# Gated recurrence block with layer norms and ternary-weight two-layer MLP

A Trainium2 kernel in raw Bass for eight cores, and a series of changes to it. Each change is traced through the code, then its result is given.

The kernel normalizes rows of `x`, transposes them by DMA into two alternating buffers `xnT`, and multiplies each 256-row chunk by `W` in `gemm1`. ACT applies the sigmoid and tanh, DVE runs the recurrence in `scan`, PE transposes the hidden tiles back, and the `Back` steps add the residual and prepare the rows for the MLP. Between these steps the generators `prep_fc` and `prep_pj` reduce the MLP weights to ternary fp8 tiles, which the later fc and projection phases multiply, in large part by a seven-product block scheme. Each engine has a `Line` that records its instructions in program order. Cross-engine and DMA dependencies are kept by explicit semaphore marks passed to `wait`, with tables such as `free`, `hT_free` and `xnT_free` holding the marks that release a buffer.

## The inputs

The reference program's inputs, by name, type and shape, before any split over the cores:

~~~text
L0_attn_x: float32 [16, 2048, 2048]
L0_attn_W: float32 [4096, 2048]
L0_attn_b: float32 [4096]
L0_ffn_w_fc: float32 [5120, 2048]
L0_ffn_w_proj: float32 [2048, 5120]
~~~

## The kernel

This version passes the check below. Parts that the changes do not touch are left out, as marked.

~~~python
import contextlib
import numpy as np
import concourse.bass as bass
import concourse.mybir as mybir
from concourse.bass_utils import run_bass_kernel_spmd
F32 = mybir.dt.float32
BF16 = mybir.dt.bfloat16
FP8 = mybir.dt.float8e4
AF = mybir.ActivationFunctionType
ALU = mybir.AluOpType
AX = mybir.AxisListType
T, C, D, H = 4096, 2048, 4096, 5120
SEQ = 2048
EPS = 1e-5
P = 128
KC = C // P
NP = C // P
CHA = 256
NA = T // CHA
TA = CHA // P
CHF = 512
NF = T // CHF
TF = CHF // P
HT = H // P
NCB = C // 512
HG = 2
NW = 5
NST = 4
NPC = 5
HH = HT // 2
NS = 14
NZ = 7
QDT = FP8
class Line:
    def __init__(self, sem):
        self.sem, self.n, self.todo, self.seen = sem, 0, [], {}
    def wait(self, *marks):
        for m in marks:
            if m is None:
                continue
            if isinstance(m, list):
                self.wait(*m)
                continue
            sem, v = m
            if self.seen.get(sem.name, 0) >= v:
                continue
            self.seen[sem.name] = v
            self.todo.append(lambda e, sem=sem, v=v: e.wait_ge(sem, v))
    def do(self, f, *marks):
        self.wait(*marks)
        self.n += 1
        sem = self.sem
        self.todo.append(lambda e: f(e).then_inc(sem, 1))
        return (sem, self.n)
    def quiet(self, f, *marks):
        self.wait(*marks)
        self.todo.append(f)
    def dma(self, slot, f, *marks):
        self.wait(*marks)
        slot.n += 16
        sem, n = slot.sem, slot.n
        self.todo.append(lambda e: f(e).then_inc(sem, 16))
        return (sem, n)
    def play(self, e):
        for f in self.todo:
            f(e)
class Slot:
    def __init__(self, sem):
        self.sem, self.n = sem, 0
class op:
    @staticmethod
    def activation(*a, **k):
        return lambda e: e.activation(*a, **k)
    @staticmethod
    def bn_aggr(*a, **k):
        return lambda e: e.bn_aggr(*a, **k)
    @staticmethod
    def bn_stats(*a, **k):
        return lambda e: e.bn_stats(*a, **k)
    @staticmethod
    def copy(*a, **k):
        return lambda e: e.copy(*a, **k)
    @staticmethod
    def dma_start(*a, **k):
        return lambda e: e.dma_start(*a, **k)
    @staticmethod
    def matmul(*a, **k):
        return lambda e: e.matmul(*a, **k)
    @staticmethod
    def memset(*a, **k):
        return lambda e: e.memset(*a, **k)
    @staticmethod
    def scalar_tensor_tensor(*a, **k):
        return lambda e: e.scalar_tensor_tensor(*a, **k)
    @staticmethod
    def tensor_copy(*a, **k):
        return lambda e: e.tensor_copy(*a, **k)
    @staticmethod
    def tensor_reduce(*a, **k):
        return lambda e: e.tensor_reduce(*a, **k)
    @staticmethod
    def tensor_scalar(*a, **k):
        return lambda e: e.tensor_scalar(*a, **k)
    @staticmethod
    def tensor_tensor(*a, **k):
        return lambda e: e.tensor_tensor(*a, **k)
    @staticmethod
    def tensor_tensor_scan(*a, **k):
        return lambda e: e.tensor_tensor_scan(*a, **k)
    @staticmethod
    def transpose(*a, **k):
        return lambda e: e.transpose(*a, **k)
def build_program():
    nc = bass.Bass("TRN2", target_bir_lowering=False)
    x_d = nc.dram_tensor("x", [T // P, P, C], F32, kind="ExternalInput").ap()
    w_d = nc.dram_tensor("W", [NP, 2, 2, P, 8 * P], F32, kind="ExternalInput").ap()
    bT_d = nc.dram_tensor("bT", [P, D // P], F32, kind="ExternalInput").ap()
    wfc_d = nc.dram_tensor("wfc", [HT, 2, P, 8 * P], F32, kind="ExternalInput").ap()
    wpj_d = nc.dram_tensor("wpj", [2, HH, 2, P, 2 * 512], F32, kind="ExternalInput").ap()
    id32_d = nc.dram_tensor("id32", [P, P], F32, kind="ExternalInput").ap()
    out_d = nc.dram_tensor("out", [T // P, P, C], F32, kind="ExternalOutput").ap()
    x1_d = nc.dram_tensor("x1_s", [T // P, P, C], F32).ap()
    qfc_d = nc.dram_tensor("qfc_s", [HT, P, KC * P], QDT).ap()
    xh_d = nc.dram_tensor("xh_s", [T // P, P, C], BF16).ap()
    w7_d = nc.dram_tensor("w7_s", [7, P, 2, HH, 512], QDT).ap()
    h_d = nc.dram_tensor("h_s", [T // P, P, HT * P], BF16).ap()
    est = contextlib.ExitStack()
    sem = lambda n: est.enter_context(nc.semaphore(n))
    slots = lambda n, k: [Slot(sem(f"{n}{i}")) for i in range(k)]
    with est:
        PE, DVE, ACT, POOL, SP = (Line(sem("s_" + n)) for n in ("pe", "dve", "act", "pool", "sp"))
        def sb(stack, n, s, d):
            return stack.enter_context(nc.sbuf_tensor(n, s, d))
# ... lines 134 to 136 left out
        def columns(name, names, w):
            t = sb(est, name, [P, w * len(names)], F32)
            return {n: t[:, w * i:w * i + w] for i, n in enumerate(names)}
# ... lines 140 to 165 left out
        NX = 7
# ... lines 167 to 175 left out
        psA = [est.enter_context(nc.psum_tensor(f"psA{i}", [P, 512], F32)) for i in range(4)]
        psB = est.enter_context(nc.psum_tensor("psB", [P, 2048], F32))
# ... lines 178 to 183 left out
        NHT = 21
# ... lines 185 to 223 left out
        d_xh = slots("d_xh", 1)[0]
        d_end = slots("d_end", 4)
        d_w = slots("d_slab", NW)
        d_xin = slots("d_xin", 1)[0]
# ... lines 228 to 231 left out
        d_q7 = slots("d_q7", 2)
        d_q = slots("d_q", 3)
        d_wq = slots("d_wq", 10)
        d_wp = slots("d_wp", 7)
        d_hs = slots("d_hs", NST)
        d_pc = slots("d_pc", NPC)
        SP.dma(d_c, op.dma_start(out=bT[:, :], in_=bT_d[:, :]))
        t_const = SP.dma(d_c, op.dma_start(out=id32[:, :], in_=id32_d[:, :]))
        t_half = DVE.do(op.memset(mhalf[:, :], -0.5))
        ring = {"at": 0, "of": 4}
# ... lines 242 to 244 left out
        def next_bank():
            n = ring["at"] % ring["of"]
            ring["at"] += 1
            return ("AB"[n // 4], n % 4), (bankA + bankB)[n]
# ... lines 249 to 251 left out
        xn1T_free = [None, None]
        free = {"xin": None, "xn": None, "nm1": None, "rs1": None, "rs2": None,
                "xn3": None, "nm3": None, "mv1": None, "mv3": None, "xr": None, "rs4": None, "sc4": None, "bs4": None}
        def scaling(n, st, src, t_in):
            mv, ve, rs, nm = sm[f"mv{n}"], s1[f"ve{n}"], s1[f"rs{n}"], s1[f"nm{n}"]
            for j in range(4):
                t = DVE.do(op.bn_stats(st[:, 6 * j:6 * j + 6], src[:, 512 * j:512 * j + 512]), t_in)
            t = DVE.do(op.bn_aggr(mv, st[:, :]), t, free[f"mv{n}"])
            DVE.do(op.tensor_scalar(out=ve, in0=mv[:, 1:2], scalar1=EPS, scalar2=None, op0=ALU.add), t)
            t = DVE.do(op.tensor_scalar(out=mv[:, 0:1], in0=mv[:, 0:1], scalar1=-1.0, scalar2=None, op0=ALU.mult), t)
            t = POOL.do(op.tensor_tensor(out=rs, in0=ve, in1=mhalf[:, :], op=ALU.pow), t, t_half, free[f"nm{n}"])
            t = POOL.do(op.tensor_tensor(out=nm, in0=mv[:, 0:1], in1=rs, op=ALU.mult), t)
            free[f"mv{n}"] = t
            return t
        def ln_stats(src, t_in):
            return scaling(1, st1, src, t_in)
        def ln_norm(src, t, out=None, *marks):
            free["nm1"] = t = ACT.do(op.activation(
                out=(xn if out is None else out)[:, :], in_=src[:, :], func=AF.Identity,
                bias=s1["nm1"], scale=s1["rs1"]), t, free["xn"] if out is None else None, *marks)
            return t
        def ln_transpose(n, t, src=None):
            k, tt = divmod(n, TA)
            t = SP.dma(d_tr[k % 2] if src is None else d_xb[1], op.dma_start(
                out=xnT[k % 2][:, :, tt * P:(tt + 1) * P], in_=(xn if src is None else src)[:, :], transpose=True),
                t, xnT_free[k % 2])
            if src is None:
                free["xn"] = t
            xnT_mark[k].append(t)
            return t
        def ln_load(n):
            return SP.dma(d_xin, op.dma_start(out=xin[:, :], in_=x_d[n]), free["xin"])
        def rows():
            t_in = ln_load(3 * TA)
            yield
            for n in range(3 * TA, T // P):
                t = ln_stats(xin, t_in)
                yield
                t = ln_norm(xin, t)
                free["xin"] = t
                yield
                ln_transpose(n, t)
                yield
                if n + 1 < T // P:
                    t_in = ln_load(n + 1)
                yield
        xh_mark = {}
        def x3_load(q, tiles=range(TF)):
            for tt in tiles:
                n = q * TF + tt
                xn1T_mark[q].append(SP.dma(d_tr[q % 2], op.dma_start(
                    out=xn1T[q % 2][:, :, tt * P:(tt + 1) * P], in_=xh_d[n], transpose=True),
                    xh_mark[n], xn1T_free[q % 2]))
        qfc_mark = {}
        stage = [s[:, :] for s in slab] + [xr[:, 0:1024], xr[:, 1024:2048]]
        slab_free = [None] * NW
        q_free = [None] * 3
        nslab = [0]
        def slab_load(src, n=3):
            i = nslab[0] % n
            nslab[0] += 1
            t = SP.dma(d_w[i], op.dma_start(out=stage[i], in_=src), slab_free[i])
            return i, t
        acc_free, acc_end = [None], [None]
        phase = [""]
        half = [False]
        def abs_pass(srcs):
            phase[0] = "abs"
            ahead = []
            for n in range(len(srcs)):
                while len(ahead) < min(3, len(srcs) - n):
                    ahead.append(slab_load(srcs[n + len(ahead)]))
                i, t = ahead.pop(0)
                acc_end[0] = slab_free[i] = ACT.do(op.activation(out=stage[i], in_=stage[i], func=AF.Abs,
                                                    accum_out=acc[:, n:n + 1]), t, acc_free[0])
                yield
        def tern_pass(srcs, thr, dst, marks):
            phase[0] = "tern"
            ahead = []
            def lower(n, i, t):
                return ACT.do(op.activation(out=qst[n % 3][:, :], in_=stage[i], func=AF.Sign, scale=1.0 - 2.0 ** -24,
                                            bias=thr, saturate=False), t, q_free[n % 3])
            def store(n, t):
                q_free[n % 3] = marks[n] = POOL.dma(d_q[n % 3], op.dma_start(out=dst(n), in_=qst[n % 3][:, :]), t)
            done = None
            for n in range(len(srcs)):
                while len(ahead) < min(3, len(srcs) - n):
                    ahead.append(slab_load(srcs[n + len(ahead)]))
                i, t = ahead.pop(0)
                k = n % 3
                if done is not None:
                    store(n - 1, done)
                t = lower(n, i, t)
                half[0] = True
                yield
                half[0] = False
                slab_free[i] = done = DVE.do(op.scalar_tensor_tensor(
                    out=qst[k][:, :], in0=stage[i], scalar=thr, in1=qst[k][:, :],
                    op0=ALU.is_gt, op1=ALU.min, saturate=False), t)
                yield
            store(len(srcs) - 1, done)
        def mean_abs(n, am, thr, nthr):
            t = DVE.do(op.tensor_reduce(out=amc["red"][:, :], in_=acc[:, 0:n], axis=AX.X, op=ALU.add),
                       acc_end[0])
            acc_free[0] = t
            ones = stage[0][:, 0:P]
            t = DVE.do(op.memset(ones, 1.0), slab_free[0])
            yield
            yield
            yield
            key, bank = next_bank()
            slab_free[0] = t = PE.do(op.matmul(bank[:, 0:1], ones, amc["red"][:, :], start=True, stop=True),
                                     t, bank_free[key])
            yield
            t = DVE.do(op.tensor_scalar(out=amc[am][:, :], in0=bank[:, 0:1], scalar1=1.0 / (H * C),
                                        scalar2=EPS, op0=ALU.mult, op1=ALU.max), t)
            bank_free[key] = t
# ... lines 369 to 374 left out
        def prep_fc():
            fcs = [wfc_d[ht, k] for ht in range(HT) for k in range(2)]
            yield from abs_pass(fcs)
            yield from mean_abs(80, "am_fc", "thr_fc", "nthr_fc")
            yield from tern_pass(fcs, amc["thr_fc"][:, :],
                                 lambda n: qfc_d[n // 2][:, (n % 2) * 1024:(n % 2 + 1) * 1024], qfc_mark)
        q7_free = [[], []]
        q7_done = []
        def prep_pj(start):
            pjs = [wpj_d[c, g, s] for c in range(2) for g in range(HH) for s in range(2)]
            yield from abs_pass(pjs)
            yield from mean_abs(80, "am_pj", "thr_pj", "nthr_pj")
            t = DVE.do(op.tensor_scalar(out=amc["amsq_pj"][:, :], in0=amc["am_pj"][:, :],
                                        scalar1=amc["am_pj"][:, :], scalar2=None, op0=ALU.mult))
# ... lines 389 to 392 left out
            def q4_half(n):
                return q4[(n // 2) % 2][:, 2 * (n % 2):2 * (n % 2) + 2, :].rearrange("p a n -> p (a n)")
            def lower(n, i, t):
                return ACT.do(op.activation(out=q4_half(n), in_=stage[i], func=AF.Sign, scale=1.0 - 2.0 ** -24,
                                            bias=amc["thr_pj"][:, :], saturate=False), t, *q7_free[(n // 2) % 2])
            def store(u, t):
                k, c, g = u % 2, u // HH, u % HH
                SP.dma(d_q7[k], op.dma_start(out=w7_d[0:2, :, c, g, :].rearrange("a p n -> p a n"),
                                             in_=q4[k][:, 0::3, :]), t)
                q7_free[k] = [SP.dma(d_q7[k], op.dma_start(
                    out=w7_d[2:7, :, c, g, :].rearrange("a p n -> p a n"), in_=q5[k][:, :, :]), t)]
            done = low = None
            for n in range(len(pjs)):
# ... lines 406 to 411 left out
                k, h = (n // 2) % 2, n % 2
                dst = q4_half(n)
                if low is None:
                    low = lower(n, i, t)
                t = DVE.do(op.scalar_tensor_tensor(
                    out=dst, in0=stage[i], scalar=amc["thr_pj"][:, :], in1=dst,
                    op0=ALU.is_gt, op1=ALU.min, saturate=False), low)
                slab_free[i] = t
                half[0] = True
                yield
                half[0] = False
                if h == 1:
# ... lines 424 to 429 left out
                if ahead:
                    low = lower(n + 1, *ahead[0])
                yield
            store(2 * HH - 1, done)
            q7_done.extend(q7_free[0] + q7_free[1])
        w_mark = {}
        w_todo = [(j, r, k) for j in range(NP) for r in range(2) for k in range(2)]
        w_ahead = []
        def w_prefetch(n, depth):
            while len(w_ahead) < min(depth, len(w_todo) - n):
                a = w_todo[n + len(w_ahead)]
                w_ahead.append(slab_load(w_d[a[0], a[1], a[2]], NW))
        def w_load():
            for n, (j, r, k) in enumerate(w_todo):
                w_prefetch(n, NW)
                i, t = w_ahead.pop(0)
                dst = wt[:, j, r, k * 1024:(k + 1) * 1024]
                if r == 0:
                    t = DVE.do(op.tensor_copy(out=dst, in_=stage[i]), t)
                else:
                    t = ACT.do(op.copy(out=dst, in_=stage[i]), t)
                slab_free[i] = t
                w_mark[j, r, k] = t
                if k == 1:
                    yield
        hT_mark = {}
        hT_free = [None] * (NHT + NX)
        gt_free = [None, None]
        gt_at, ngt = {}, [0]
        def hid(k, j):
            n = k * NP + j
            if n < 3:
                return NHT + n
            if NP - 4 <= n < NP:
                return NHT + 3 + n - (NP - 4)
            return n - 3 if n < NP else (n - NX) % NHT
        def hT(k, j, a, b):
            i = hid(k, j)
            return hTr[:, i, a:b] if i < NHT else hTx[:, i - NHT, a:b]
        def gemm1(k, j):
            key, bank = next_bank()
            PE.wait(bank_free[key], *xnT_mark[k])
            for role in range(2):
                if k == 0:
                    PE.wait(w_mark[j, role, 0], w_mark[j, role, 1])
                for ct in range(KC):
                    f = op.matmul(
                        bank[:, role * CHA:(role + 1) * CHA], wt[:, j, role, ct * P:(ct + 1) * P],
                        xnT[k % 2][:, ct, :], start=(ct == 0), stop=(ct == KC - 1))
                    if role == 1 and ct == KC - 1:
                        t = PE.do(f)
                    else:
                        PE.quiet(f)
            wt_read[j] = t
            if j == NP - 1:
                xnT_free[k % 2] = t
            return key, bank, t
        def scan(k, j, key, bank, t):
            n, i = ngt[0] % 2, hid(k, j)
            ngt[0] += 1
            if k % (SEQ // CHA) == 0:
                init, t0 = 0.0, None
            else:
                init, t0 = hT(k - 1, j, CHA - 1, CHA), hT_mark[k - 1, j]
            ACT.do(op.activation(out=gt[n][:, :], in_=bank[:, 0:CHA], func=AF.Sigmoid,
                                 bias=bT[:, j:j + 1]), t, t_const, gt_free[n])
            t = ACT.do(op.activation(out=hT(k, j, 0, CHA), in_=bank[:, CHA:2 * CHA], func=AF.Tanh,
                                     bias=bT[:, NP + j:NP + j + 1]), hT_free[i])
            bank_free[key] = t
            t = DVE.do(op.tensor_tensor_scan(
                out=hT(k, j, 0, CHA), data0=gt[n][:, :], data1=hT(k, j, 0, CHA), initial=init,
                op0=ALU.mult, op1=ALU.add), t, t0)
            gt_free[n] = t
            hT_mark[k, j] = t
        t_trans = {}
        def trans(k, tt, pairs):
            for j in pairs:
                i = hid(k, j)
                PE.wait(hT_mark[k, j], *(bank_free["B", b] for b in range(4)), t_const)
                t = PE.do(op.transpose(
                    psB[:, j * P:(j + 1) * P], hT(k, j, tt * P, (tt + 1) * P), id32[:, :]))
                t_trans[k, tt] = t
                if tt == TA - 1:
                    hT_free[i] = t
        class Back:
            def __init__(self, k):
                self.k, self.t, self.buf, self.t_x = k, {}, {}, {}
            def x(self, tt):
                row = self.k * TA + tt
                other = self.k == 0 and tt == 1
                self.buf[tt] = xr2 if other else xr
                before = slab_free[0:2] if other else [free["xr"], slab_free[3], slab_free[4]]
                self.t_x[tt] = POOL.dma(d_xr[other], op.dma_start(out=self.buf[tt][:, :], in_=x_d[row]), *before)
            def s(self, tt):
                for j in range(4):
                    tb = DVE.do(op.bn_stats(st2[:, 6 * j:6 * j + 6], psB[:, 512 * j:512 * j + 512]),
                                t_trans[self.k, tt])
                t = DVE.do(op.bn_aggr(sm["mv2"][:, :], st2[:, :]), tb)
                t = DVE.do(op.tensor_scalar(out=s1["ve2"][:, :], in0=sm["mv2"][:, 1:2], scalar1=EPS,
                                            scalar2=None, op0=ALU.add), t)
                self.t[tt] = POOL.do(op.tensor_tensor(out=s1["rs2"][:, :], in0=s1["ve2"][:, :], in1=mhalf[:, :],
                                                      op=ALU.pow), t, t_half, free["rs2"])
            def t_(self, tt):
                buf = self.buf[tt]
                row = self.k * TA + tt
                self.tn = DVE.do(op.scalar_tensor_tensor(
                    out=nm2[:, row:row + 1], in0=sm["mv2"][:, 0:1], scalar=-1.0, in1=s1["rs2"][:, :],
# ... lines 537 to 540 left out
                for b in range(4):
                    bank_free["B", b] = t
                free["rs2"] = self.t[tt] = t
                x1_mark[row] = POOL.dma(d_st[buf is xr2], op.dma_start(out=x1_d[row], in_=buf[:, :]), t)
            def s3(self, tt):
                self.t[tt] = scaling(3, st2, self.buf[tt], self.t[tt])
            def n3(self, tt):
                row, buf = self.k * TA + tt, self.buf[tt]
                t = ACT.do(op.activation(out=xn3[:, :], in_=buf[:, :], func=AF.Identity,
                                         bias=s1["nm3"][:, :], scale=s1["rs3"][:, :]),
                           self.t[tt], free["xn3"])
                free["nm3"] = t
                free["xn3"] = xh_mark[row] = POOL.dma(d_xh, op.dma_start(out=xh_d[row], in_=xn3[:, :]), t)
                if buf is xr2:
                    slab_free[0] = slab_free[1] = [x1_mark[row], t]
                else:
                    free["xr"] = [x1_mark[row], t]
# ... lines 558 to 564 left out
        def wq_load(g):
            wq_mark[g] = SP.dma(
                d_wq[g], op.dma_start(out=wq[:, 4 * g:4 * g + 4, :], in_=qfc_d[4 * g:4 * g + 4].rearrange("a p c -> p a c")),
                wt_read[4 + g], *(qfc_mark[8 * g + m] for m in range(8)))
        def z_next():
            i = nz[0] % NZ
            nz[0] += 1
            return i
        def hst_next():
            i = nhst[0] % NST
            nhst[0] += 1
            return i
        def hst_of(q, i):
            return (hst_b if q else hst_a)[i]
        def h_store(q, i, ht, t):
            m = POOL.dma(d_hs[i], op.dma_start(
                out=h_d[q * TF:(q + 1) * TF, :, ht * P:(ht + HG) * P].rearrange("a p c -> p a c"),
                in_=hst_of(q, i)[:, :, :, :].rearrange("p a s b -> p a (s b)")), t)
            hst_free[i] = [m]
            h_mark[q].append(m)
# ... lines 585 to 610 left out
        def wq_of(g, r, c):
            return wq[:, g + HH * (r - 1), (c - 1) * K2 * P:c * K2 * P]
        def wx_make(g, *marks):
            DVE.wait(wq_mark[g // 4], wq_mark[(g + HH) // 4], *marks)
            for n, (a, b) in enumerate((((1, 1), (2, 2)), ((1, 1), (1, 2)), ((2, 1), (2, 2)))):
                t = DVE.do(op.tensor_tensor(out=wx[g][:, n, :], in0=wq_of(g, *a), in1=wq_of(g, *b), op=ALU.add,
                                            saturate=False))
            wx_mark[g] = t
        def wx_place(g):
            DVE.do(op.tensor_tensor(out=wq_of(g, 1, 2), in0=wq_of(g, 1, 2), in1=wq_of(g, 2, 2), op=ALU.subtract,
                                    saturate=False), wx_mark[g], fc_read[g + HH])
            wx_mark[g] = DVE.do(op.tensor_tensor(out=wq_of(g, 2, 1), in0=wq_of(g, 1, 1), in1=wq_of(g, 2, 1),
                                                 op=ALU.subtract, saturate=False))
        def w_operand(g, m, ct):
            c = slice(ct * P, (ct + 1) * P)
            if m in (1, 5, 2):
                return wx[g][:, {1: 0, 5: 1, 2: 2}[m], c]
            return wq_of(g, *{3: (1, 1), 4: (2, 2), 7: (1, 2), 6: (2, 1)}[m])[:, c]
        def b_of(x, r, c):
            return x[:, (r - 1) * K2:r * K2, (c - 1) * T2:c * T2]
        t_mark = {}
        def t_make(q):
            x, o = xn1T[q % 2], xn1T[(q + 1) % 2]
            at["t"] = {3: b_of(o, 1, 1), 1: b_of(o, 1, 2), 7: b_of(o, 2, 1), 4: b_of(o, 2, 2), 6: tx[:, :, :],
                       5: b_of(x, 2, 2), 2: b_of(x, 1, 1)}
            DVE.wait(fc_read[HT - 1], st_end[0], *xn1T_mark[q])
            for m, a, b, o in ((3, (1, 2), (2, 2), ALU.subtract), (1, (1, 1), (2, 2), ALU.add),
                               (7, (2, 1), (2, 2), ALU.add), (4, (2, 1), (1, 1), ALU.subtract),
                               (6, (1, 1), (1, 2), ALU.add)):
                t_mark[q, m] = DVE.do(op.tensor_tensor(out=at["t"][m], in0=b_of(x, *a), in1=b_of(x, *b), op=o))
        def seven(q, g):
# ... lines 642 to 644 left out
            def put(r, c, bank, t):
                zi[r, c] = z = z_next()
                zm[r, c] = ACT.do(op.copy(out=zb[z][:, :], in_=bank), t, z_free[z])
                return zm[r, c]
            def add(r, c, bank, t, how="add"):
                z = zb[zi[r, c]][:, :]
                a, b, o = {"add": (z, bank, ALU.add), "sub": (z, bank, ALU.subtract), "rsub": (bank, z, ALU.subtract)}[how]
                zm[r, c] = DVE.do(op.tensor_tensor(out=z, in0=a, in1=b, op=o), t, zm[r, c])
                return zm[r, c]
# ... lines 654 to 664 left out
            for m in (5, 2, 3, 1, 7, 4, 6):
                key, bank = next_bank()
                PE.wait(bank_free[key], t_mark.get((q, m)), wx_mark[g], wx_mark[g + 1])
                for s in range(2):
                    for ct in range(K2):
# ... lines 670 to 700 left out
        NPR = T // P // 2
# ... lines 702 to 708 left out
        st4_free = [None, None]
        def w7_load(m, *marks):
            for c in range(2):
                w7_mark[m] = SP.dma(d_wp[m - 1], op.dma_start(out=w7[m, c][:, :, :], in_=w7_d[W7_AT[m]][:, c]),
                                    *marks, *q7_done)
        def a_load(p, r, c):
            i, marks = pc_free.pop(0)
            t = 2 * p + r - 1
            a_at[p, r, c] = i
            a_mark[p, r, c] = SP.dma(d_pc[i], op.dma_start(
                out=pc[i][:, :, :], in_=h_d[t][:, (c - 1) * HH * P:c * HH * P].rearrange("p (a b) -> p a b", a=HH)),
                *marks, *h_mark[t // TF])
        def a_of(p, rc):
            return pc[a_at[p, rc // 10, rc % 10]]
        def a_sum(p, m, a, b, o):
            i = nsum[0] % 2
            nsum[0] += 1
            t = DVE.do(op.tensor_tensor(out=hsum[i][:, :, :], in0=a_of(p, a)[:, :, :], in1=a_of(p, b)[:, :, :], op=o),
                       a_mark[p, a // 10, a % 10], a_mark[p, b // 10, b % 10], *s_free[i])
            s_mark[p, m] = (i, t)
            return t
        def product(p, m, use):
# ... lines 731 to 739 left out
            for c in range(2):
                key, bank = next_bank()
                PE.wait(bank_free[key])
                for ht in range(HH):
                    f = op.matmul(bank, lhs[:, ht, :], w7[m, c][:, ht, :], start=(ht == 0), stop=(ht == HH - 1))
                    if ht == HH - 1:
                        t = PE.do(f)
                    else:
                        PE.quiet(f)
                bank_free[key] = use(c, bank, t)
# ... lines 750 to 753 left out
        def y_at(r, h, c):
            return y[r - 1][:, ((h - 1) * 2 + c) * 512:((h - 1) * 2 + c + 1) * 512]
        def y_set(r, h, c, bank, t):
            y_mark[r, h, c] = ACT.do(op.copy(out=y_at(r, h, c), in_=bank), t, *y_free[r - 1])
            return y_mark[r, h, c]
        def y_add(r, h, c, bank, t, how="add", last=False):
            a, b, o = {"add": (bank, y_at(r, h, c), ALU.add), "sub": (y_at(r, h, c), bank, ALU.subtract),
                       "rsub": (bank, y_at(r, h, c), ALU.subtract)}[how]
            m = DVE.do(op.tensor_tensor(out=y_at(r, h, c), in0=a, in1=b, op=o), t, y_mark[r, h, c])
            y_mark[r, h, c] = m
            if last:
                n = (h - 1) * 2 + c
                y_mark[r, h, c] = DVE.do(op.bn_stats(st4[r - 1][:, 6 * n:6 * n + 6], y_at(r, h, c)), m, st4_free[r - 1])
            return m
        def use3(c, bank, t):
            y_set(1, 2, c, bank, t)
            return y_set(2, 2, c, bank, t)
        def use1(c, bank, t):
            m = y_set(1, 1, c, bank, t)
            DVE.wait(m)
            return y_add(2, 2, c, bank, t)
        def use5(c, bank, t):
            y_add(1, 2, c, bank, t, last=True)
            return y_add(1, 1, c, bank, t, "sub")
        def use7(c, bank, t):
            return y_add(1, 1, c, bank, t)
        def use4(c, bank, t):
            m = y_set(2, 1, c, bank, t)
            DVE.wait(m)
            return y_add(1, 1, c, bank, t, "sub", last=True)
        def use2(c, bank, t):
            y_add(2, 1, c, bank, t, "rsub", last=True)
            return y_add(2, 2, c, bank, t, "sub")
        def use6(c, bank, t):
            return y_add(2, 2, c, bank, t, last=True)
        def xb_load(t):
            for i in range(2):
                k = nxb[0] % 2
                nxb[0] += 1
                xb_mark[t, i] = SP.dma(d_xb[k], op.dma_start(out=xb[k][:, :], in_=x1_d[t][:, i * 1024:(i + 1) * 1024]),
                                       xb_free[k], x1_mark[t])
        def ln4(t, r, pieces):
            m = DVE.do(op.bn_aggr(sm["mv4"][:, :], st4[r - 1][:, :]), *(y_mark[r, h, c] for h in (1, 2) for c in (0, 1)),
                       free["bs4"])
            st4_free[r - 1] = m
            m = DVE.do(op.tensor_scalar(out=s1["ve4"][:, :], in0=sm["mv4"][:, 1:2],
                                        scalar1=amc["amsq_pj"][:, :], scalar2=EPS,
                                        op0=ALU.mult, op1=ALU.add), m)
            m = POOL.do(op.tensor_tensor(out=s1["rs4"][:, :], in0=s1["ve4"][:, :], in1=mhalf[:, :],
                                         op=ALU.pow), m, t_half, free["rs4"])
            m = DVE.do(op.tensor_scalar(out=s1["sc4"][:, :], in0=s1["rs4"][:, :],
                                        scalar1=amc["am_pj"][:, :], scalar2=None, op0=ALU.mult), m, free["sc4"])
            free["rs4"] = m
            mb = DVE.do(op.scalar_tensor_tensor(
                out=s1["bs4"][:, :], in0=sm["mv4"][:, 0:1], scalar=-1.0, in1=s1["sc4"][:, :],
                op0=ALU.mult, op1=ALU.mult), m, free["bs4"])
            mb = DVE.do(op.tensor_tensor(out=s1["bs4"][:, :], in0=s1["bs4"][:, :], in1=nm2[:, t:t + 1], op=ALU.add), mb)
            w = 1024 // pieces
            for i in range(2):
                x = xb[i]
                for j in range(pieces):
                    c = slice(j * w, (j + 1) * w)
                    cy = slice(i * 1024 + j * w, i * 1024 + (j + 1) * w)
                    m = ACT.do(op.activation(out=x[:, c], in_=x[:, c], func=AF.Identity,
                                             bias=s1["bs4"][:, :]), mb, xb_mark[t, i])
                    free["bs4"] = m
                    m = DVE.do(op.scalar_tensor_tensor(
                        out=x[:, c], in0=y[r - 1][:, cy], scalar=s1["sc4"][:, :], in1=x[:, c],
                        op0=ALU.mult, op1=ALU.add), m)
                    free["sc4"] = m
                    if pieces == 2:
                        SP.dma(d_end[2 * i + j], op.dma_start(out=out_d[t][:, cy], in_=x[:, c]), m)
                        continue
                    xb_free[i] = POOL.dma(d_st[i], op.dma_start(out=out_d[t][:, cy], in_=x[:, c]), m)
            y_free[r - 1] = [m]
        def pair(p):
            nxt = p + 1 < NPR
            m3 = product(p, 3, use3)
            if nxt:
                a_load(p + 1, 1, 1)
            a_sum(p, 5, 11, 12, ALU.add)
            product(p, 1, use1)
            xb_load(2 * p)
            t = a_sum(p, 7, 12, 22, ALU.subtract)
            pc_free.append((a_at[p, 1, 2], [t]))
            product(p, 5, use5)
            if nxt:
                a_load(p + 1, 2, 2)
            t2 = a_sum(p, 2, 21, 22, ALU.add)
            product(p, 7, use7)
            t = a_sum(p, 6, 21, 11, ALU.subtract)
            pc_free.append((a_at[p, 1, 1], [t, m3]))
            pc_free.append((a_at[p, 2, 1], [t]))
            m4 = product(p, 4, use4)
            pc_free.append((a_at[p, 2, 2], [m4, t2]))
            ln4(2 * p, 1, 1)
            if nxt:
                a_load(p + 1, 1, 2)
                a_load(p + 1, 2, 1)
            product(p, 2, use2)
            xb_load(2 * p + 1)
            if nxt:
                a_sum(p + 1, 1, 11, 22, ALU.add)
            product(p, 6, use6)
            ln4(2 * p + 1, 2, 1 if nxt else 2)
        def step(g, n=1):
            for _ in range(n):
                if g is None or next(g, "end") == "end":
                    return
        def drain(g):
            for _ in g:
                pass
        PREP = prep_fc()
        owed = [0.0]
        def prep_steps(g, rate):
            owed[0] += rate
            while owed[0] >= 1.0:
                owed[0] -= 1.0
                step(g)
        t_a = SP.dma(d_xin, op.dma_start(out=xin[:, :], in_=x_d[0]))
        t_b = SP.dma(d_xb[0], op.dma_start(out=xs[:, :], in_=x_d[1]))
        w_prefetch(0, NW)
        wl = w_load()
        t_a = ln_stats(xin, t_a)
        step(wl)
        free["xin"] = t_a = ln_norm(xin, t_a)
        ln_transpose(0, t_a)
        t_a = ln_load(2)
        t_b = ln_stats(xs, t_b)
        step(wl)
        t_b = ln_norm(xs, t_b, xn3)
        t_3 = ln_transpose(1, t_b, xn3)
        t_b = SP.dma(d_xb[0], op.dma_start(out=xs[:, :], in_=x_d[3]), t_b)
        step(wl)
        t_a = ln_stats(xin, t_a)
        free["xin"] = t_a = ln_norm(xin, t_a)
        ln_transpose(2, t_a)
        step(wl)
        t_b = ln_stats(xs, t_b)
        t_b = ln_norm(xs, t_b, xn3, t_3)
        hT_free[13:NHT] = [t_b] * (NHT - 13)
        hT_free[NHT + 3:] = [ln_transpose(3, t_b, xn3)] * 4
        ROWS = rows()
        BACK = {3: "s0", 4: "t0", 5: "q0", 7: "n0", 8: "x1 s1", 11: "t1", 12: "q1", 14: "n1"}
        def back_do(back, parts):
            for p in parts.split():
                part = {"x": back.x, "s": back.s, "t": back.t_, "q": back.s3, "n": back.n3}[p[0]]
                part(int(p[1]))
        def back_slot(back, j):
            if j < 3:
                trans(back.k, 0, [12 + j])
            back_do(back, BACK.get(j, ""))
        def back_late(back, j):
            if j == 2:
                trans(back.k, 0, [15])
            if j == 6:
                trans(back.k, 1, range(NP))
        AHEAD = 12
        for j in range(NP):
            step(wl, 2)
            if j >= 13:
                trans(0, 0, range(11) if j == 13 else [j - 3])
            scan(0, j, *gemm1(0, j))
            if j >= NP - AHEAD:
                scan(1, j - (NP - AHEAD), *gemm1(1, j - (NP - AHEAD)))
            if j == 4:
                t_a = ln_load(4)
            if j == 7:
                free["xin"] = t_a = ln_norm(xin, ln_stats(xin, t_a))
            if j == 8:
                t_b = ln_load(5)
            if j == 13:
                t_b = ln_stats(xin, t_b)
            if j == 15:
                ln_transpose(4, t_a)
        back = Back(0)
        late = []
        for j in range(AHEAD, NP):
            n = j - AHEAD
            if n == 0:
                free["xin"] = t_b = ln_norm(xin, t_b)
            if n == 1:
                ln_transpose(5, t_b)
            if n == 2:
                step(ROWS)
            if n == 0:
                trans(0, 0, [13, 14, 15])
            back_do(back, {0: "x0 x1", 1: "s0", 2: "t0", 3: "q0 s1"}[n])
            late.append((j, gemm1(1, j)))
            if n == 2:
                trans(0, 1, range(NP))
                free["xn3"] = t_trans[0, 1]
            if n >= 2:
                for m, g in late:
                    scan(1, m, *g)
                late = []
        q_free = [t_trans[0, 1]] * 3
        for k in range(2, NA):
            last = k == NA - 1
            for j in range(NP):
                if k == 2 and j < 3:
                    if j == 0:
                        first, back = back, Back(1)
                        free["xn3"] = [t_trans[0, 1], hT_mark[1, NP - 1]]
                        back_do(first, "t1 n0")
                    if j == 1:
                        back_do(first, "q1")
                        back_do(back, "x0")
                    if j == 2:
                        back_do(first, "n1")
                        trans(1, 0, range(15))
                else:
                    back_slot(back, j)
                if j >= 14:
                    trans(k, 0, {14: range(10), 15: (10, 11)}[j])
                if last:
                    if j == 4:
                        xn1T_free[0] = wt_read[1]
                        x3_load(0)
                elif j in (0, 2, 3, 4, 7, 9, 10, 11):
                    step(ROWS)
                twice = phase[0] == "tern" and j in (6, 9)
                if phase[0] != "tern":
                    step(PREP, (k, j) > (2, 1))
                elif j in (1, 2, 6, 9, 10, 13, 14, 15):
                    step(PREP)
                if last and j in (11, 13):
                    wq_load((j - 11) // 2)
                g = gemm1(k, j)
                back_late(back, j)
                if j == 5:
                    wait5 = g
                else:
                    if j == 6:
                        scan(k, 5, *wait5)
                    scan(k, j, *g)
                if half[0]:
                    step(PREP)
                if twice:
                    step(PREP, 2)
            back = Back(k)
            back_do(back, "x0")
        drain(PREP)
        xn1T_free[1] = wt_read[NP - 1]
        PREP2 = prep_pj(wt_read[NP - 1])
        def prep_two(rate):
            prep_steps(PREP2, rate)
            if half[0]:
                step(PREP2)
        for ht in range(HT):
            if ht < NP:
                back_slot(back, ht)
                if ht == NP - 1:
                    a_end = (PE.sem, PE.n), (DVE.sem, DVE.n), (ACT.sem, ACT.n), *q_free
            if ht in (15, 21, 27, 33):
                x3_load(1, [(ht - 15) // 6])
# ... lines 1010 to 1018 left out
        q7_free[0] = q7_free[1] = [m for f in hst_free for m in f]
        hst_free = [[free["xr"]] + f for f in hst_free]
        ring["of"], ring["at"] = 8, 0
        plain = list(range(NS, HH)) + list(range(HH + NS, HT))
        FIRST = 2
        for q in range(1, NF):
# ... lines 1025 to 1033 left out
            for g in range(0, NS, 2):
                for n, _ in enumerate(seven(q, g)):
                    if not last and n < 6:
                        prep_two(0.34 if phase[0] == "abs" else 0.28)
            xn1T_free[(q + 1) % 2] = st_end[0]
            if last:
# ... lines 1040 to 1068 left out
        for s in d_end:
            SP.wait((s.sem, s.n))
        for s in d_st:
            SP.wait((s.sem, s.n))
            POOL.wait((s.sem, s.n))
        with nc.Block() as block:
            @block.sync
            def _(e):
                SP.play(e)
            @block.tensor
            def _(e):
                PE.play(e)
            @block.vector
            def _(e):
                DVE.play(e)
            @block.scalar
            def _(e):
                ACT.play(e)
            @block.gpsimd
            def _(e):
                POOL.play(e)
# ... lines 1090 to 1108 left out
~~~

## The check

Each version is built for the chip and then run in the instruction-level simulator with its race detector on. The run must end, and the outputs must be finite and agree with the reference within bounds. A version can fail by a data race (a PSUM bank conflict among them), a semaphore race, a deadlock, NaN or inf, wrong values, a read of memory that it has not written, or a refusal by the build. The simulator fills memory that was never written with NaN and refuses most reads of bytes that still belong to an earlier tile.

## Change 1, to the kernel above

~~~diff
--- before.py
+++ after.py
@@ -282,18 +282,18 @@
         def ln_load(n):
             return SP.dma(d_xin, op.dma_start(out=xin[:, :], in_=x_d[n]), free["xin"])
         def rows():
-            t_in = ln_load(3 * TA)
+            t_in = ln_load(TA)
             yield
-            for n in range(3 * TA, T // P):
+            for n in range(TA, T // P):
                 t = ln_stats(xin, t_in)
                 yield
                 t = ln_norm(xin, t)
                 free["xin"] = t
                 yield
-                ln_transpose(n, t)
-                yield
                 if n + 1 < T // P:
                     t_in = ln_load(n + 1)
+                yield
+                ln_transpose(n, t)
                 yield
         xh_mark = {}
         def x3_load(q, tiles=range(TF)):
~~~

The change starts the `rows` generator at row `TA` in place of row `3 * TA`, and issues each next `ln_load` one step before the current row's `ln_transpose`. Two things are to be checked: whether every `ln_transpose` of a chunk is in `xnT_mark[k]` before `gemm1(k, 0)` takes its waits, and whether each write into `xnT[k % 2]` follows the last matmul that reads its earlier contents.

`ln_transpose` files its mark by `k, tt = divmod(n, TA)` and `xnT_mark[k].append(t)`, with `TA` = 2. The hand-written calls for rows 0 to 5 mark chunks 0, 1 and 2. `ROWS` takes one step in the second loop, the load of row 2, and eight steps at k = 2. Four steps make a row, so rows 2 and 3 are processed again, and row 3's transpose at j == 11 goes into `xnT_mark[1]`. When `gemm1(3, 0)` reaches `PE.wait(bank_free[key], *xnT_mark[k])`, no transpose has been filed under chunk 3.

The repeated transposes wait on `xnT_free[1]`, set by `gemm1(1, NP - 1)` in the second loop, so these writes follow the earlier reads of `xnT[1]`.

`gemm1(3, 0)` reads that same buffer. Row 3's mark is also in `free["xn"]`, but the ACT wait on it belongs to row 4's normalization at k = 3, j == 2, which is queued later. PE can read `xnT[1]` while row 3's transpose is still writing it: a data race.

Verdict: it fails with a data race.

Result: the version failed with a data race.

~~~text
RaceCondition: Single-core race (core 0)
READ(xnT1) without proper synchronization with prior op WRITE(xnT1) that updates d_tr1 to 48, but this READ only waited on d_tr1 >= 32. The prior op is SDMA packets on HWDGE queue of SP (qSPDynamicHW) engines 0,1,2,3,4,5,6,7,8,9,10,11,12,13,14,15 (#93 on engine 0).
Prior Instruction I-215 :  SP DmaTransposeAnt out=[dt.bfloat16@xnT1_set+128:[[4096, 128], [256, 16], [1, 128]]] in=[dt.bfloat16@xn_set:[[2048, 128], [1, 2048]]] tile_src_rows=16 tile_src_cols=128  update:S[d_tr1]+=16
Current Instruction I-3193 :  PE Matmult out=[dt.float32@psA0_set:[[512, 128], [1, 256]]] in=[dt.bfloat16@xnT1_set:[[4096, 128], [1, 256]], dt.bfloat16@wt_set:[[65536, 128], [1, 128]]] start_tensor_calc=True stop_tensor_calc=False tile_size=(128, 128) tile_position=(0, 0) 
~~~

## Change 2, to the kernel above

~~~diff
--- before.py
+++ after.py
@@ -332,7 +332,7 @@
                 return ACT.do(op.activation(out=qst[n % 3][:, :], in_=stage[i], func=AF.Sign, scale=1.0 - 2.0 ** -24,
                                             bias=thr, saturate=False), t, q_free[n % 3])
             def store(n, t):
-                q_free[n % 3] = marks[n] = POOL.dma(d_q[n % 3], op.dma_start(out=dst(n), in_=qst[n % 3][:, :]), t)
+                q_free[n % 3] = marks[n] = ACT.dma(d_q[n % 3], op.dma_start(out=dst(n), in_=qst[n % 3][:, :]), t)
             done = None
             for n in range(len(srcs)):
                 while len(ahead) < min(3, len(srcs) - n):
@@ -954,7 +954,6 @@
                 if k == 2 and j < 3:
                     if j == 0:
                         first, back = back, Back(1)
-                        free["xn3"] = [t_trans[0, 1], hT_mark[1, NP - 1]]
                         back_do(first, "t1 n0")
                     if j == 1:
                         back_do(first, "q1")
~~~

The change issues the `qst` stores of `tern_pass` from ACT in place of POOL, and removes the assignment of `free["xn3"]` at `k == 2`, `j == 0`. Two things are to be checked: whether ACT's wait for `done` before each store never depends on later ACT work, and whether `n3` writes `xn3` only after every scan and transpose has read the bytes it covers.

`store(n - 1, done)` waits on DVE's `scalar_tensor_tensor` of tile n - 1, and that instruction waits on `lower` of tile n - 1, which ACT received one trip earlier. The wait reaches back only, so the stores cannot block ACT for good.

`hid(0, 15)` is `NHT + 6`, slot 6 of `hTx`. The line `hT_free[NHT + 3:] = [ln_transpose(3, t_b, xn3)] * 4` ties slots 3 to 6 to `xn3`: four tiles of 256 fp32 are 4096 bytes, as are 2048 bf16. `scan(1, 15)` takes `hT(k - 1, j, CHA - 1, CHA)` as `init`, so DVE reads the last column of slot 6.

`n3(0)` runs at k = 2, j == 0 and waits on `self.t[0]`, set by "q0" before `scan(1, 15)` is issued, and on `free["xn3"]`, now only `t_trans[0, 1]` from n == 2. On ACT it stands behind that scan's tanh, but the DVE scan also starts only after the tanh. Both are then free to run, and ACT can overwrite the initial column before DVE reads it.

Verdict: it fails with a data race.

Result: the version failed with a data race.

~~~text
RaceCondition: Single-core race (core 0)
READ(hTx) without proper synchronization with prior op WRITE(xn3) which is Activation instruction #103, but this READ is only synchronized with Activation instructions through #102.
Prior Instruction I-28028 : ACT Activation out=[dt.bfloat16@xn3_set:[[2048, 128], [1, 2048]]] in=[dt.float32@xr_set:[[2048, 128], [1, 2048]], dt.float32@s1_set+7:[[12, 128], [1, 1]], dt.float32@s1_set+6:[[12, 128], [1, 1]], 0] func=ActivationFunctionType.Identity  update:S[s_act]++1
[cut]
~~~

## Change 3, to the kernel above

~~~diff
--- before.py
+++ after.py
@@ -332,7 +332,7 @@
                 return ACT.do(op.activation(out=qst[n % 3][:, :], in_=stage[i], func=AF.Sign, scale=1.0 - 2.0 ** -24,
                                             bias=thr, saturate=False), t, q_free[n % 3])
             def store(n, t):
-                q_free[n % 3] = marks[n] = POOL.dma(d_q[n % 3], op.dma_start(out=dst(n), in_=qst[n % 3][:, :]), t)
+                q_free[n % 3] = marks[n] = ACT.dma(d_q[n % 3], op.dma_start(out=dst(n), in_=qst[n % 3][:, :]), t)
             done = None
             for n in range(len(srcs)):
                 while len(ahead) < min(3, len(srcs) - n):
@@ -458,11 +458,7 @@
         gt_at, ngt = {}, [0]
         def hid(k, j):
             n = k * NP + j
-            if n < 3:
-                return NHT + n
-            if NP - 4 <= n < NP:
-                return NHT + 3 + n - (NP - 4)
-            return n - 3 if n < NP else (n - NX) % NHT
+            return NHT + n if n < NX else (n - NX) % NHT
         def hT(k, j, a, b):
             i = hid(k, j)
             return hTr[:, i, a:b] if i < NHT else hTx[:, i - NHT, a:b]
@@ -821,9 +817,6 @@
                         out=x[:, c], in0=y[r - 1][:, cy], scalar=s1["sc4"][:, :], in1=x[:, c],
                         op0=ALU.mult, op1=ALU.add), m)
                     free["sc4"] = m
-                    if pieces == 2:
-                        SP.dma(d_end[2 * i + j], op.dma_start(out=out_d[t][:, cy], in_=x[:, c]), m)
-                        continue
                     xb_free[i] = POOL.dma(d_st[i], op.dma_start(out=out_d[t][:, cy], in_=x[:, c]), m)
             y_free[r - 1] = [m]
         def pair(p):
~~~

The change issues the `qst` stores from ACT, maps the first `NX` hidden tiles to `hTx` in `hid`, and sends the last row's pieces out through POOL on `d_st`. Two things are to be checked: whether each slot that `hid` names is written only after its earlier contents have been read, and whether the closing waits on `d_st` cover every output store.

Tiles 0 to 6 now map to `hTx`, tile n from 7 on to `(n - NX) % NHT`. `hTx` slots 3 to 6 take (0, 3) to (0, 6), and their tanh waits on `hT_free[i]`, row 3's transpose out of `xn3`. `n3` later waits on `[t_trans[0, 1], hT_mark[1, NP - 1]]`, which follows both transposes and the scans of chunk 1. `hTr` slots 0 to 3 hold (0, 7) to (0, 10) and are rewritten by scans (1, 12) to (1, 15), issued after `trans(0, 1, range(NP))` has set `hT_free`. The scan that reads a tile's last column comes more than two scans before its slot is reused, and `gt_free[n]` over two buffers makes ACT wait for it. Tiles from 16 on keep their slots.

The last row's four pieces go out as two POOL stores per `d_st[i]`, each raising `s.n` by 16, from disjoint 512-column slices. The closing waits use the final `s.n`, so they cover all stores. `d_end` stays at 0, and `self.seen.get(sem.name, 0) >= v` skips that wait. Each `qst` store on ACT waits on `done`, which rests on `lower` of the same tile, already ahead on ACT, and `lower` still waits on `q_free[n % 3]` before it rewrites a tile.

Verdict: it passes the check.

Result: the version passed the check.

## Change 4, to the kernel above

~~~diff
--- before.py
+++ after.py
@@ -282,9 +282,9 @@
         def ln_load(n):
             return SP.dma(d_xin, op.dma_start(out=xin[:, :], in_=x_d[n]), free["xin"])
         def rows():
-            t_in = ln_load(3 * TA)
+            t_in = ln_load(2 * TA)
             yield
-            for n in range(3 * TA, T // P):
+            for n in range(2 * TA, T // P):
                 t = ln_stats(xin, t_in)
                 yield
                 t = ln_norm(xin, t)
@@ -332,7 +332,7 @@
                 return ACT.do(op.activation(out=qst[n % 3][:, :], in_=stage[i], func=AF.Sign, scale=1.0 - 2.0 ** -24,
                                             bias=thr, saturate=False), t, q_free[n % 3])
             def store(n, t):
-                q_free[n % 3] = marks[n] = POOL.dma(d_q[n % 3], op.dma_start(out=dst(n), in_=qst[n % 3][:, :]), t)
+                q_free[n % 3] = marks[n] = ACT.dma(d_q[n % 3], op.dma_start(out=dst(n), in_=qst[n % 3][:, :]), t)
             done = None
             for n in range(len(srcs)):
                 while len(ahead) < min(3, len(srcs) - n):
~~~

The change starts the `rows` generator at row `2 * TA` in place of row `3 * TA`, and issues the `qst` stores of `tern_pass` from ACT in place of POOL. Two things are to be checked: whether `qst[n % 3]` is rewritten only after its store has completed, and whether `xnT_mark[k]` holds both transposes of chunk `k`, with `xnT[k % 2]` then left unwritten, while `gemm1(k, j)` reads it.

Trip n of `tern_pass` calls `store(n - 1, done)` before `lower(n, i, t)`, so `q_free[n % 3]` is by then the mark of store n - 3, at 16 per store. `lower` waits on it, and DVE's rewrite of the tile waits on `lower`. The first place holds.

Rows 4 and 5 already reach `xnT[0]` through `ln_transpose(4, t_a)` and `ln_transpose(5, t_b)`. `ROWS` now loads row 4 again in the second loop. At k = 2 it takes statistics at j == 0, normalizes at j == 2 and transposes row 4 into `xnT[0]` at j == 3. That transpose waits on `xnT_free[0]`, set by `gemm1(0, NP - 1)`, and on the normalization, queued on ACT behind the tanh of `scan(2, 1)`. It therefore follows `gemm1(2, 1)`. `gemm1(2, 2)`, issued after the normalization, also reads `xnT[0]`, and nothing the transpose waits on covers it: a data race.

Rows 6 and 7 likewise arrive after `gemm1(3, 0)` is issued, a second fault met one chunk later.

Verdict: it fails with a data race.

Result: the version failed with a data race.

~~~text
RaceCondition: Single-core race (core 0)
WRITE(xnT0) without proper synchronization with prior op READ(xnT0) which is PE instruction #1152, but this WRITE is only synchronized with PE instructions through #1120. The current op is SDMA packets on HWDGE queue of SP (qSPDynamicHW) engines 0,1,2,3,4,5,6,7,8,9,10,11,12,13,14,15 (#82 on engine 0).
Prior Instruction I-2711 :  PE Matmult out=[dt.float32@psA2_set+256:[[512, 128], [1, 256]]] in=[dt.bfloat16@xnT0_set:[[4096, 128], [1, 256]], dt.bfloat16@wt_set+10240:[[65536, 128], [1, 128]]] start_tensor_calc=True stop_tensor_calc=False tile_size=(128, 128) tile_position=(0, 0) 
Current Instruction I-194 :  SP DmaTransposeAnt out=[dt.bfloat16@xnT0_set:[[4096, 128], [256, 16], [1, 128]]] in=[dt.bfloat16@xn_set:[[2048, 128], [1, 2048]]] tile_src_rows=16 tile_src_cols=128  update:S[d_tr0]+=16
~~~

## Change 5, to the kernel above

~~~diff
--- before.py
+++ after.py
@@ -332,7 +332,7 @@
                 return ACT.do(op.activation(out=qst[n % 3][:, :], in_=stage[i], func=AF.Sign, scale=1.0 - 2.0 ** -24,
                                             bias=thr, saturate=False), t, q_free[n % 3])
             def store(n, t):
-                q_free[n % 3] = marks[n] = POOL.dma(d_q[n % 3], op.dma_start(out=dst(n), in_=qst[n % 3][:, :]), t)
+                q_free[n % 3] = marks[n] = ACT.dma(d_q[n % 3], op.dma_start(out=dst(n), in_=qst[n % 3][:, :]), t)
             done = None
             for n in range(len(srcs)):
                 while len(ahead) < min(3, len(srcs) - n):
@@ -916,16 +916,7 @@
             scan(0, j, *gemm1(0, j))
             if j >= NP - AHEAD:
                 scan(1, j - (NP - AHEAD), *gemm1(1, j - (NP - AHEAD)))
-            if j == 4:
-                t_a = ln_load(4)
-            if j == 7:
-                free["xin"] = t_a = ln_norm(xin, ln_stats(xin, t_a))
-            if j == 8:
-                t_b = ln_load(5)
-            if j == 13:
-                t_b = ln_stats(xin, t_b)
-            if j == 15:
-                ln_transpose(4, t_a)
+            step(ROWS, {9: 1, 11: 2, 12: 1, 13: 1, 15: 2}.get(j, 0))
         back = Back(0)
         late = []
         for j in range(AHEAD, NP):
~~~

The change issues the `qst` stores from ACT and replaces the hand-written loads, statistics, normalization and transpose of rows 4 and 5 in the first loop with steps of `ROWS`. Two things are to be checked: whether rows 4 and 5 reach `xnT[0]` with their own statistics before `gemm1(2, 0)`, and whether transposes issued by `ROWS` write `xnT[1]` only after `gemm1(1, j)` has read it.

`rows` begins with `t_in = ln_load(3 * TA)`, row 6. The map `{9: 1, 11: 2, 12: 1, 13: 1, 15: 2}` loads row 6 at j == 9, normalizes it at 11, transposes it at 12, loads row 7 at 13 and normalizes it at 15. With `ln_transpose(4, t_a)` removed, row 4's half of `xnT[0]` keeps row 0, and `ln_transpose(5, t_b)` sends values normalized from row 7. Chunk 2 is wrong, which shows only when outputs are compared.

Row 6 belongs to chunk 3, so its transpose at j == 12 writes `xnT[1]`. The mark that would release chunk 1 is put in `xnT_free[1]` by `gemm1(1, NP - 1)`, issued later, in the second loop. The transpose's other mark, row 6's normalization, stands on ACT behind the tanh of `scan(1, 7)`, which places it after `gemm1(1, 7)`. `gemm1(1, 8)` at j == 12 and `gemm1(1, 9)` at j == 13 still read chunk 1 from `xnT[1]`, unordered against the write. This race is met before chunk 2 is multiplied.

Verdict: it fails with a data race.

Result: the version failed with a data race.

~~~text
RaceCondition: Single-core race (core 0)
WRITE(xnT1) without proper synchronization with prior op READ(xnT1) which is PE instruction #748, but this WRITE is only synchronized with PE instructions through #640. The current op is SDMA packets on HWDGE queue of SP (qSPDynamicHW) engines 0,1,2,3,4,5,6,7,8,9,10,11,12,13,14,15 (#75 on engine 0).
Prior Instruction I-2276 :  PE Matmult out=[dt.float32@psA3_set:[[512, 128], [1, 256]]] in=[dt.bfloat16@xnT1_set:[[4096, 128], [1, 256]], dt.bfloat16@wt_set+36864:[[65536, 128], [1, 128]]] start_tensor_calc=True stop_tensor_calc=False tile_size=(128, 128) tile_position=(0, 0) 
Current Instruction I-182 :  SP DmaTransposeAnt out=[dt.bfloat16@xnT1_set:[[4096, 128], [256, 16], [1, 128]]] in=[dt.bfloat16@xn_set:[[2048, 128], [1, 2048]]] tile_src_rows=16 tile_src_cols=128  update:S[d_tr1]+=16
~~~

## Change 6, to the kernel above

~~~diff
--- before.py
+++ after.py
@@ -332,7 +332,7 @@
                 return ACT.do(op.activation(out=qst[n % 3][:, :], in_=stage[i], func=AF.Sign, scale=1.0 - 2.0 ** -24,
                                             bias=thr, saturate=False), t, q_free[n % 3])
             def store(n, t):
-                q_free[n % 3] = marks[n] = POOL.dma(d_q[n % 3], op.dma_start(out=dst(n), in_=qst[n % 3][:, :]), t)
+                q_free[n % 3] = marks[n] = ACT.dma(d_q[n % 3], op.dma_start(out=dst(n), in_=qst[n % 3][:, :]), t)
             done = None
             for n in range(len(srcs)):
                 while len(ahead) < min(3, len(srcs) - n):
~~~

The change issues the `qst` stores of `tern_pass` from the ACT queue in place of the POOL queue, with the same `d_q` slots and marks. Two things are to be checked: whether the DVE result that ACT awaits before each store depends only on ACT work already issued, and whether `lower` rewrites `qst[n % 3]` only after the store that reads it has completed.

In trip n - 1 `lower` puts its activation on ACT, the DVE `scalar_tensor_tensor` waits on that mark, and `done` is the DVE mark. Trip n then calls `store(n - 1, done)` ahead of `lower` for tile n. The order on ACT is `lower` of n - 1, store n - 1, `lower` of n. The store needs DVE work that itself needs only the first of these. Whatever stands ahead of that instruction on DVE was queued earlier and waits on marks that earlier calls returned, so no wait points forward and ACT resumes.

When `lower` handles tile n, `q_free[n % 3]` holds store n - 3's mark, or `t_trans[0, 1]` in the first three trips. Each store adds 16 to its `d_q` slot, and store n follows the wait for store n - 3, so a slot has one store in flight. By the Trainium skill's page on DMA, the full increment means the data has landed. DVE's in-place write waits on `lower`, so no tile changes under its store, and `wq_load` waits on the same counts through `qfc_mark`.

Verdict: it passes the check.

Result: the version passed the check.

## Change 7, on top of change 6

~~~diff
--- before.py
+++ after.py
@@ -332,16 +332,16 @@
                 return ACT.do(op.activation(out=qst[n % 3][:, :], in_=stage[i], func=AF.Sign, scale=1.0 - 2.0 ** -24,
                                             bias=thr, saturate=False), t, q_free[n % 3])
             def store(n, t):
-                q_free[n % 3] = marks[n] = ACT.dma(d_q[n % 3], op.dma_start(out=dst(n), in_=qst[n % 3][:, :]), t)
+                q_free[n % 3] = marks[n] = SP.dma(d_q[n % 3], op.dma_start(out=dst(n), in_=qst[n % 3][:, :]), t)
             done = None
             for n in range(len(srcs)):
                 while len(ahead) < min(3, len(srcs) - n):
                     ahead.append(slab_load(srcs[n + len(ahead)]))
                 i, t = ahead.pop(0)
                 k = n % 3
+                t = lower(n, i, t)
                 if done is not None:
                     store(n - 1, done)
-                t = lower(n, i, t)
                 half[0] = True
                 yield
                 half[0] = False
~~~

The change issues the `qst` stores of `tern_pass` from SP in place of ACT, and places the store of tile `n - 1` after `lower` of tile `n`. Two things are to be checked: whether `q_free[n % 3]` already names the store of tile `n - 3` when `lower` takes it, and whether SP's wait for `done` depends on no load queued behind it on SP.

Trip m records store m - 1, now after `lower` of tile m. Store n - 3 is therefore recorded in trip n - 2, two trips before `lower` takes tile n. Store n - 2 follows in trip n - 1 under another index, and store n - 1, the one moved, writes `q_free[(n - 1) % 3]`. So `q_free[n % 3]` is store n - 3's mark, or `t_trans[0, 1]` in the first three trips, and the activation waits for that store's full count before it rewrites `qst[n % 3]`.

In trip n SP receives the load of tile n + 2 and then store n - 1. `min(3, len(srcs) - n)` keeps three tiles ahead, so tile n - 1's load was queued in an earlier trip. `done` needs `lower` of tile n - 1, which needs that load and store n - 4, both ahead on SP. The load of tile n + 2 reuses tile n - 1's stage slot and waits on `slab_free[i]`, the same DVE mark as `done`. SP thus waits on nothing queued behind it, and `wq_load` still waits on `qfc_mark`.

Verdict: it passes the check.

Result: the version passed the check.
